# Gated linear-recurrence block and ternary SiLU feed-forward added to the input

A Trainium2 kernel in raw Bass, and a series of changes to it. Each change is traced through the code, then its result is given.

The kernel normalises two sequences of 512 tokens, transposes them on Tensor, and feeds a recurrent branch (convolution, gates, scan) and a ternary-weight gated feed-forward; both are summed in PSUM and added to `x_sb`. Products run on values split into a high and a low part, such as `xt_hi` and `xt_lo`. The ten hidden steps of `HJ` rotate through three PSUM slots and three-entry `silu` and `g` rings: Tensor computes, Scalar applies SiLU, Vector multiplies, Pool subtracts to get the low part. SBUF and PSUM buffers are reused heavily, for example `silu` lies in `w_raw`, `g` in `w13_raw` and the scan states in the slots' banks. Each engine has its own instruction stream, and counting semaphores are all that orders one engine against another.

## The inputs

The reference program's inputs, by name, type and shape:

~~~text
L0_attn_x: float32 [2, 512, 256]
L0_attn_w_y: float32 [256, 256]
L0_attn_b_y: float32 [256]
L0_attn_w_x: float32 [256, 256]
L0_attn_b_x: float32 [256]
L0_attn_conv_w: float32 [4, 256]
L0_attn_conv_b: float32 [256]
L0_attn_a_param: float32 [256]
L0_attn_w_ig: float32 [256, 256]
L0_attn_b_ig: float32 [256]
L0_attn_w_ag: float32 [256, 256]
L0_attn_b_ag: float32 [256]
L0_attn_w_out: float32 [256, 256]
L0_attn_b_out: float32 [256]
L0_ffn_w1: float32 [682, 256]
L0_ffn_w3: float32 [682, 256]
L0_ffn_w2: float32 [256, 682]
~~~

## The kernel

This version passes the check below.

~~~python
from contextlib import ExitStack
import concourse.bass as bass
from concourse import mybir
P = 128
SEQS, SEQ = 2, 512
TOKENS = SEQS * SEQ
D = 256
HIDDEN = 682
TAPS = 4
KC = D // P
TILES = SEQ // P
FULL = HIDDEN // P
TAIL = HIDDEN - FULL * P
HALF = 64
W3_AT = FULL * P + HALF
W13 = W3_AT + HIDDEN
EPS = 1e-5
WARM = 12
WEIGHTS = D * HIDDEN
B_Y, B_X, CONV_B, A_PARAM, B_IG, B_AG, CONV_W = (KC * i for i in range(7))
PARAMS = CONV_W + KC * TAPS
WX, WY, WIG, WAG, WOUT = range(5)
def build(nc: bass.Bass, x, dense, w13t, w2t, params, b_out, out):
    f32, f32r, bf16 = mybir.dt.float32, mybir.dt.float32r, mybir.dt.bfloat16
    ALU, ACT = mybir.AluOpType, mybir.ActivationFunctionType
    x_dram = x.rearrange("(s t p) d -> s p t d", s=SEQS, p=P)
    out_dram = out.rearrange("(s t p) d -> s p t d", s=SEQS, p=P)
    ctx = ExitStack()
    with ctx:
        def sb(name, shape, dt=f32):
            return ctx.enter_context(nc.sbuf_tensor(name, shape, dt))
        def sem(name):
            return ctx.enter_context(nc.semaphore(name))
        x_sb = sb("x_sb", [P, SEQS, TILES, D])
        xn_y = sb("xn_y", [P, SEQS * TILES * D])
        xn = xn_y[:, :].rearrange("p (s t d) -> p s t d", s=SEQS, t=TILES)
        y = xn_y[:, :].rearrange("p (s c n) -> p s c n", s=SEQS, c=KC)
        xt_hi = sb("xt_hi", [P, SEQS, KC, SEQ], f32r)
        xt_lo = sb("xt_lo", [P, SEQS, KC, SEQ], f32r)
        w_raw = sb("w_raw", [P, 5, KC, D])
        w_hi = sb("w_hi", [P, 5, KC, D], f32r)
        w_lo = sb("w_lo", [P, 5, KC, D], f32r)
        w13_raw = sb("w13_raw", [P, KC, W13])
        w13_q = sb("w13_q", [P, KC, W13], f32r)
        below = sb("below", [P, KC, W13], bf16)
        w2_raw = sb("w2_raw", [P, FULL + 1, D])
        w2_q = sb("w2_q", [P, FULL + 1, D], f32r)
        mult = sb("mult", [P, SEQS, KC, SEQ])
        conv = sb("conv", [P, SEQS, KC, SEQ])
        conv_hi = sb("conv_hi", [P, SEQS, KC, SEQ], f32r)
        conv_lo = sb("conv_lo", [P, SEQS, KC, SEQ], f32r)
        tx = sb("tx", [P, SEQS, KC, SEQ])
        ta = sb("ta", [P, SEQS, KC, SEQ])
        g_hi = sb("g_hi", [P, FULL, SEQS, SEQ], f32r)
        g_lo = sb("g_lo", [P, FULL, SEQS, SEQ], f32r)
        hy_hi, hy_lo = conv_hi, conv_lo
        gt = sb("gt", [P, SEQS, SEQ], f32r)
        gt_hi = sb("gt_hi", [P, SEQS, SEQ], f32r)
        RING = 3
        par = sb("par", [P, PARAMS])
        half_b = sb("half_b", [P, 2 * KC])
        a_rate = sb("a_rate", [P, KC])
        sp_e = sb("sp_e", [P, 3, KC])
        b_row = sb("b_row", [1, D])
        b_split = sb("b_split", [1, 2, D], f32r)
        ident = sb("ident", [P, P])
        ones = sb("ones", [P, P])
        stats = sb("stats", [P, SEQS, TILES, 6])
        mv = sb("mv", [P, SEQS, TILES, 2])
        v_eps = sb("v_eps", [P, SEQS, TILES])
        power = sb("power", [P, TILES])
        rstd = sb("rstd", [P, SEQS, TILES])
        b_tap = sb("b_tap", [P, TAPS, KC])
        conv_c = sb("conv_c", [P, TAPS, KC])
        gelu_in = sb("gelu_in", [P, 2])
        abs_sum = sb("abs_sum", [P, 4])
        thr = sb("thr", [P, 2, 2])
        scale = sb("scale", [P, 3])
        thr2 = sb("thr2", [P, 2])
        quarter = sb("quarter", [P, 1])
        s32 = sb("s32", [P, 1])
        w_flat = w_raw[:, :, :, :].rearrange("p m c n -> p (m c n)")
        silu = w_flat[:, 0:RING * SEQ].rearrange("p (r n) -> p r n", r=RING)
        silu_t = below[:, :, :].rearrange("p c n -> p (c n)").bitcast(f32)[:, 0:TOKENS]
        w13_flat = w13_raw[:, :, :].rearrange("p c n -> p (c n)")
        g = w13_flat[:, 0:RING * SEQ].rearrange("p (r n) -> p r n", r=RING)
        slot = [ctx.enter_context(nc.psum_tensor(f"slot{i}", [P, 2, SEQ], f32)) for i in range(4)]
        T_SLOT, X_SLOT, Y_SLOT = (0, 1), (2, 0), (3, 1)
        GX_SLOT, GA_SLOT = (2, 3), (0, 1)
        H_SLOT = ((2, 0, 1, 2, 0), (1, 2, 0, 1, 2))
        TAIL_SLOT = 3
        O_TILES = ((range(0, 2), range(2, 4)), (range(0, 2), range(2, 3), range(3, 4)))
        O_BANK = ((slot[3][:, 0], slot[3][:, 1]), (slot[0][:, 0], slot[0][:, 1], slot[1][:, 0]))
        S_BANK = (slot[1][:, 1], slot[2][:, 0], slot[2][:, 1])
        def state(s, c):
            return S_BANK[(KC * s + c) % len(S_BANK)]
        O_ALL = [(s, i) for s in range(SEQS) for i in range(len(O_TILES[s]))]
        sums13 = slot[3][:, 0, 0:2]
        sum2 = slot[2][:, 0, 0:2]
        WARM_SLOT = 3
        g_t = slot[TAIL_SLOT][:, :, :].rearrange("p s n -> p (s n)")
        halves = (slice(0, SEQ // 2), slice(SEQ // 2, SEQ))
        def xt_bank(s, h):
            return slot[T_SLOT[s]][:, h].rearrange("p (c n) -> p c n", c=KC)
        x_loaded = [sem(f"x_loaded{i}") for i in range(TILES + 2)]
        w_loaded = [sem(f"w_loaded{m}") for m in range(5)]
        w1_loaded, w3_loaded = sem("w1_loaded"), sem("w3_loaded")
        w2_loaded = sem("w2_loaded")
        par_loaded, b_out_loaded = sem("par_loaded"), sem("b_out_loaded")
        gt_pads_set = sem("gt_pads_set")
        b_hi_set, b_split_set, b_placed = sem("b_hi_set"), sem("b_split_set"), sem("b_placed")
        out_stored = sem("out_stored")
        ones_set = sem("ones_set")
        consts_set, ident_set = sem("consts_set"), sem("ident_set")
        quarter_set = sem("quarter_set")
        gaps_set = sem("gaps_set")
        stats_set, mv_set, v_set, rstd_set = sem("stats_set"), sem("mv_set"), sem("v_set"), sem("rstd_set")
        power_set = sem("power_set")
        b_tap_set, conv_c_set = sem("b_tap_set"), sem("conv_c_set")
        xn_set, xt_psum, xt_hi_set, xt_lo_set = sem("xn_set"), sem("xt_psum"), sem("xt_hi_set"), sem("xt_lo_set")
        w_hi_set = sem("w_hi_set")
        w_lo_set = sem("w_lo_set")
        wout_hi_set, wout_lo_set = sem("wout_hi_set"), sem("wout_lo_set")
        g_hi_end_set = sem("g_hi_end_set")
        sp_abs, sp_exp, sp_log, rate_set, half_b_set = (
            sem("sp_abs"), sem("sp_exp"), sem("sp_log"), sem("rate_set"), sem("half_b_set"))
        abs13_set, abs2_set, sum13_psum, sum2_psum = (
            sem("abs13_set"), sem("abs2_set"), sem("sum13_psum"), sem("sum2_psum"))
        thr_set, scale2_set, s2_ready = sem("thr_set"), sem("scale2_set"), sem("s2_ready")
        below_set, w13_q_set, w2_q_set = sem("below_set"), sem("w13_q_set"), sem("w2_q_set")
        xb_psum = sem("xb_psum")
        tap_set, tap_step, conv_set = sem("tap_set"), sem("tap_step"), sem("conv_set")
        conv_hi_set, conv_lo_set = sem("conv_hi_set"), sem("conv_lo_set")
        y_psum, y_set = sem("y_psum"), sem("y_set")
        gx_psum, ga_psum, tx_set, ta_set = sem("gx_psum"), sem("ga_psum"), sem("tx_set"), sem("ta_set")
        a_set, a2_set, a2_act_set, mult_set, mult0_set = sem("a_set"), sem("a2_set"), sem("a2_act_set"), sem("mult_set"), sem("mult0_set")
        nx_step, nx_set, nx1_set = sem("nx_step"), sem("nx_set"), sem("nx1_set")
        a_psum, h_set, hy_set = sem("a_psum"), sem("h_set"), sem("hy_set")
        h_psum, silu_set, g_set, g_hi_set, g_lo_set = (
            sem("h_psum"), sem("silu_set"), sem("g_set"), sem("g_hi_set"), sem("g_lo_set"))
        t_psum, silu_t_set, g_t_set, gt_hi_set, gt_lo_set = (
            sem("t_psum"), sem("silu_t_set"), sem("g_t_set"), sem("gt_hi_set"), sem("gt_lo_set"))
        hy_hi_set, hy_lo_set = sem("hy_hi_set"), sem("hy_lo_set")
        o_psum, o_set = sem("o_psum"), sem("o_set")
        ON_ACT = FULL + 1
        HJ = [(s, j) for s in range(SEQS) for j in range(FULL)]
        def store(queue, n):
            s, i = O_ALL[n]
            queue.wait_ge(o_set, n + 1)
            t = slice(O_TILES[s][i].start, O_TILES[s][i].stop)
            queue.dma_start(out_dram[s][:, t], x_sb[:, s, t]).then_inc(out_stored, 16)
        block = ctx.enter_context(nc.Block())
        @block.sync
        def _(sp):
            def square(m):
                sp.dma_start(w_raw[:, m], dense[m].rearrange("(c p) n -> p c n", p=P)).then_inc(w_loaded[m], 16)
            for i, t in enumerate((slice(0, 1), slice(1, 2), slice(2, TILES))):
                sp.dma_start(x_sb[:, 0, t], x_dram[0][:, t]).then_inc(x_loaded[i], 16)
            square(WX)
            for i in range(2):
                t = slice(i * TILES // 2, (i + 1) * TILES // 2)
                sp.dma_start(x_sb[:, 1, t], x_dram[1][:, t]).then_inc(x_loaded[TILES + i], 16)
            square(WY)
            square(WIG)
            square(WAG)
            w13_dram = w13t.rearrange("(c p) n -> p c n", p=P)
            sp.dma_start(w13_raw[:, :, 0:HIDDEN], w13_dram[:, :, 0:HIDDEN]).then_inc(w1_loaded, 16)
            sp.dma_start(w13_raw[:, :, W3_AT:W13], w13_dram[:, :, HIDDEN:2 * HIDDEN]).then_inc(w3_loaded, 16)
            sp.dma_start(w2_raw[:, 0:FULL], w2t[0:FULL * P].rearrange("(j p) n -> p j n", p=P)).then_inc(w2_loaded, 16)
            sp.wait_ge(gaps_set, 2)
            sp.dma_start(w2_raw[0:TAIL, FULL], w2t[FULL * P:HIDDEN]).then_inc(w2_loaded, 16)
            sp.dma_start(w2_raw[HALF:HALF + TAIL, FULL], w2t[FULL * P:HIDDEN]).then_inc(w2_loaded, 16)
            square(WOUT)
            sp.dma_start(b_row[:, :], b_out.rearrange("(o d) -> o d", o=1)).then_inc(b_out_loaded, 16)
            sp.wait_ge(w2_q_set, 1)
            sp.wait_ge(b_split_set, 1)
            for k in range(2):
                sp.dma_start(w2_q[TAIL + k:TAIL + k + 1, FULL].bitcast(f32), b_split[:, k].bitcast(f32)).then_inc(b_placed, 16)
            for n in (0, 1, 2, 4):
                store(sp, n)
            sp.wait_ge(out_stored, 16 * len(O_ALL))
        @block.gpsimd
        def _(pool):
            nc.gpsimd.memset(ones[:, :], 1.0).then_inc(ones_set, 1)
            nc.gpsimd.memset(ident[:, :], 0.0).then_inc(consts_set, 1)
            nc.gpsimd.memset(w13_raw[:, :, HIDDEN:W3_AT], 0.0).then_inc(gaps_set, 1)
            nc.gpsimd.memset(w2_raw[:, FULL, :], 0.0).then_inc(gaps_set, 1)
            pool.wait_ge(consts_set, 1)
            nc.gpsimd.affine_select(out=ident[:, :], in_=ident[:, :], compare_op=ALU.not_equal, fill=1.0, base=0,
                                    pattern=[[-1, P]], channel_multiplier=1).then_inc(ident_set, 1)
            nc.gpsimd.memset(power[:, :], -0.5).then_inc(power_set, 1)
            nc.gpsimd.memset(abs_sum[:, 3:4], 0.0).then_inc(consts_set, 1)
            pool.wait_ge(gaps_set, 2)
            pool.wait_ge(ident_set, 1)
            pool.wait_ge(power_set, 1)
            pool.wait_ge(consts_set, 2)
            nc.gpsimd.memset(gt[32:HALF].bitcast(f32), 1.0).then_inc(gt_pads_set, 1)
            pool.wait_ge(gt_pads_set, 1)
            def square_hi(m):
                pool.wait_ge(w_loaded[m], 16)
                nc.gpsimd.tensor_copy(w_hi[:, m], w_raw[:, m]).then_inc(w_hi_set, 1)
            def square_lo(m, chunks=range(KC)):
                pool.wait_ge(w_hi_set, m + 1)
                c = slice(chunks.start, chunks.stop)
                nc.gpsimd.tensor_tensor(w_lo[:, m, c], w_raw[:, m, c], w_hi[:, m, c].bitcast(f32), ALU.subtract).then_inc(w_lo_set, len(chunks))
            def rates():
                pool.wait_ge(sp_log, 1)
                nc.gpsimd.tensor_scalar(sp_e[:, 0], par[:, A_PARAM:A_PARAM + KC], 0.0, None, ALU.max).then_inc(rate_set, 1)
                pool.wait_ge(rate_set, 1)
                nc.gpsimd.tensor_tensor(sp_e[:, 1], sp_e[:, 0], sp_e[:, 2], ALU.add).then_inc(rate_set, 1)
                pool.wait_ge(rate_set, 2)
                nc.gpsimd.tensor_scalar(a_rate[:, :], sp_e[:, 1], -4.0, None, ALU.mult).then_inc(rate_set, 1)
            def rstd_of(s, tiles, ready):
                pool.wait_ge(mv_set, TILES * s + tiles.stop)
                nc.gpsimd.tensor_scalar(v_eps[:, s, tiles], mv[:, s, tiles, 1], EPS, None, ALU.add).then_inc(v_set, 1)
                pool.wait_ge(v_set, ready)
                pool.wait_ge(power_set, 1)
                nc.gpsimd.tensor_tensor(rstd[:, s, tiles], v_eps[:, s, tiles], power[:, tiles], ALU.pow).then_inc(rstd_set, 1)
            def tap_biases():
                pool.wait_ge(par_loaded, 16)
                for k in range(TAPS):
                    nc.gpsimd.tensor_tensor(b_tap[:, k], par[:, CONV_W + KC * k:CONV_W + KC * (k + 1)], par[:, B_X:B_X + KC], ALU.mult).then_inc(b_tap_set, 1)
            def tap_sum(i):
                pool.wait_ge(b_tap_set, TAPS)
                if i:
                    pool.wait_ge(conv_c_set, i)
                sum_so_far = conv_c[:, i - 1] if i else par[:, CONV_B:CONV_B + KC]
                nc.gpsimd.tensor_tensor(conv_c[:, i], sum_so_far, b_tap[:, TAPS - 1 - i], ALU.add).then_inc(conv_c_set, 1)
            def half_biases():
                nc.gpsimd.tensor_scalar(half_b[:, :], par[:, B_IG:B_IG + 2 * KC], 0.5, None, ALU.mult).then_inc(half_b_set, 1)
            def lo_of_conv(s, c):
                pool.wait_ge(conv_hi_set, KC * s + c + 1)
                nc.gpsimd.tensor_tensor(conv_lo[:, s, c], conv[:, s, c], conv_hi[:, s, c].bitcast(f32), ALU.subtract).then_inc(conv_lo_set, 1)
            def lo_of_g(n):
                s, j = HJ[n]
                if n < ON_ACT:
                    pool.wait_ge(g_hi_set, n + 1)
                else:
                    pool.wait_ge(g_hi_end_set, n - ON_ACT + 1)
                nc.gpsimd.tensor_tensor(g_lo[:, j, s], g[:, n % RING], g_hi[:, j, s].bitcast(f32), ALU.subtract).then_inc(g_lo_set, 1)
            tap_biases()
            tap_sum(0)
            rstd_of(0, slice(0, TILES // 2), 1)
            rstd_of(0, slice(TILES // 2, TILES), 2)
            for i in range(1, TAPS):
                tap_sum(i)
            pool.wait_ge(xn_set, TILES)
            square_lo(WX)
            square_lo(WY, range(0, 1))
            rstd_of(1, slice(0, TILES // 2), 3)
            rstd_of(1, slice(TILES // 2, TILES), 4)
            pool.wait_ge(xn_set, 2 * TILES)
            square_lo(WY, range(1, KC))
            for m in (WIG, WAG):
                square_hi(m)
                square_lo(m)
            lo_of_conv(0, 0)
            pool.wait_ge(conv_lo_set, 1)
            nc.gpsimd.memset(gt[96:P].bitcast(f32), 0.0).then_inc(gt_pads_set, 1)
            pool.wait_ge(gt_pads_set, 2)
            lo_of_conv(0, 1)
            half_biases()
            lo_of_conv(1, 0)
            rates()
            lo_of_conv(1, 1)
            pool.wait_ge(nx_step, SEQS)
            pool.wait_ge(b_hi_set, 1)
            nc.gpsimd.tensor_tensor(b_split[:, 1], b_row[:, :], b_split[:, 0].bitcast(f32), ALU.subtract).then_inc(b_split_set, 1)
            for n in range(2 * FULL):
                lo_of_g(n)
                if n == 1:
                    pool.wait_ge(wout_hi_set, 1)
                    nc.gpsimd.tensor_tensor(w_lo[:, WOUT], w_raw[:, WOUT], w_hi[:, WOUT].bitcast(f32), ALU.subtract).then_inc(wout_lo_set, 1)
            def gated_products(c):
                pool.wait_ge(mult0_set, 1)
                pool.wait_ge(nx_step, SEQS)
                pool.wait_ge(mult_set, KC + c + 1)
                nc.gpsimd.tensor_tensor(tx[:, 1, c], tx[:, 1, c], mult[:, 1, c], ALU.mult).then_inc(nx1_set, 1)
            for c in range(KC):
                gated_products(c)
            for s in range(SEQS):
                for c in range(KC):
                    pool.wait_ge(hy_hi_set, KC * s + c + 1)
                    nc.gpsimd.tensor_tensor(hy_lo[:, s, c], tx[:, s, c], hy_hi[:, s, c].bitcast(f32), ALU.subtract).then_inc(hy_lo_set, 1)
        @block.scalar
        def _(act):
            act.dma_start(par[:, :], params).then_inc(par_loaded, 16)
            def square_hi(m):
                act.wait_ge(w_loaded[m], 16)
                nc.scalar.activation(w_hi[:, m], w_raw[:, m], ACT.Copy).then_inc(w_hi_set, 1)
            def xt_hi_of(s):
                for h in range(2):
                    act.wait_ge(xt_psum, 2 * s + h + 1)
                    nc.scalar.activation(xt_hi[:, s, :, halves[h]], xt_bank(s, h), ACT.Copy).then_inc(xt_hi_set, 1)
            junk_a = tx[:, :, :, :].rearrange("p s c n -> p (s c n)")
            junk_b = ta[:, :, :, :].rearrange("p s c n -> p (s c n)")
            junk_c = g_hi[:, :, :, :].rearrange("p j s n -> p (j s n)")
            def abs_sum_of(src, chunks, junk, col, done):
                parts, n = src.shape[0], src.shape[-1]
                out = junk[0:parts, 0:chunks * n]
                if chunks > 1:
                    out = out.rearrange("p (c n) -> p c n", c=chunks)
                nc.scalar.activation(out, src, ACT.Abs, accum_out=abs_sum[0:parts, col:col + 1]).then_inc(done, 1)
            act.wait_ge(par_loaded, 16)
            a_par = par[:, A_PARAM:A_PARAM + KC]
            nc.scalar.activation(sp_e[:, 0], a_par, ACT.Abs).then_inc(sp_abs, 1)
            act.wait_ge(sp_abs, 1)
            nc.scalar.activation(sp_e[:, 1], sp_e[:, 0], ACT.Exp, scale=-1.0).then_inc(sp_exp, 1)
            act.wait_ge(sp_exp, 1)
            nc.scalar.activation(sp_e[:, 2], sp_e[:, 1], ACT.Ln, bias=1.0).then_inc(sp_log, 1)
            def newest_tap(s):
                act.wait_ge(conv_c_set, TAPS)
                act.wait_ge(xb_psum, s + 1)
                k = TAPS - 1
                for c in range(KC):
                    nc.scalar.activation(conv[:, s, c, k:], slot[X_SLOT[s]][:, c, k:], ACT.Identity,
                                         scale=par[:, CONV_W + KC * k + c:CONV_W + KC * k + c + 1],
                                         bias=conv_c[:, k, c:c + 1]).then_inc(tap_set, 1)
            def gelu_of(s):
                act.wait_ge(y_psum, s + 1)
                for c in range(KC):
                    nc.scalar.activation(y[:, s, c], slot[Y_SLOT[s]][:, c], ACT.Gelu,
                                         bias=par[:, B_Y + c:B_Y + c + 1]).then_inc(y_set, 1)
            def silu_of(n):
                s, j = HJ[n]
                act.wait_ge(h_psum, n + 1)
                if n >= RING:
                    act.wait_ge(g_set, n - RING + 1)
                if n >= RING + ON_ACT:
                    act.wait_ge(g_hi_end_set, n - RING - ON_ACT + 1)
                nc.scalar.activation(silu[:, n % RING], slot[H_SLOT[s][j]][:, 0], ACT.Silu,
                                     scale=scale[:, 0:1]).then_inc(silu_set, 1)
            def g_hi_of(n):
                s, j = HJ[n]
                act.wait_ge(g_set, n + 1)
                nc.scalar.activation(g_hi[:, j, s], g[:, n % RING], ACT.Copy).then_inc(g_hi_set, 1)
            def tail_hi():
                act.wait_ge(g_t_set, 1)
                nc.scalar.activation(gt_hi[HALF:HALF + TAIL].rearrange("p s n -> p (s n)"), g_t[HALF:HALF + TAIL], ACT.Copy).then_inc(gt_hi_set, 1)
            def tail_hi_moved():
                act.wait_ge(gt_hi_set, 1)
                act.wait_ge(gt_pads_set, 2)
                nc.scalar.activation(gt[0:TAIL], gt_hi[HALF:HALF + TAIL].bitcast(f32), ACT.Copy).then_inc(gt_hi_set, 1)
            def conv_hi_of(s, c):
                act.wait_ge(conv_set, KC * s + c + 1)
                nc.scalar.activation(conv_hi[:, s, c], conv[:, s, c], ACT.Copy).then_inc(conv_hi_set, 1)
            def gate_x(s):
                act.wait_ge(half_b_set, 1)
                act.wait_ge(gx_psum, s + 1)
                for c in range(KC):
                    nc.scalar.activation(tx[:, s, c], slot[GX_SLOT[s]][:, c], ACT.Tanh,
                                         scale=0.5, bias=half_b[:, c:c + 1]).then_inc(tx_set, 1)
            def gate_a(s):
                act.wait_ge(ga_psum, s + 1)
                for c in range(KC):
                    nc.scalar.activation(ta[:, s, c], slot[GA_SLOT[s]][:, c], ACT.Tanh,
                                         scale=0.5, bias=half_b[:, KC + c:KC + c + 1]).then_inc(ta_set, 1)
            def decays(s):
                act.wait_ge(rate_set, 3)
                for c in range(KC):
                    act.wait_ge(ta_set, KC * s + c + 1)
                    nc.scalar.activation(ta[:, s, c], ta[:, s, c], ACT.Exp, scale=a_rate[:, c:c + 1],
                                         bias=a_rate[:, c:c + 1]).then_inc(a_set, 1)
            def mult_of(s, c):
                act.wait_ge(quarter_set, 1)
                if s == 0:
                    act.wait_ge(a2_set, 1)
                else:
                    act.wait_ge(a2_act_set, c + 1)
                if s == 0:
                    act.wait_ge(mult0_set, c + 2)
                dst = mult[:, 1, c] if s else state(0, c)
                nc.scalar.activation(dst[:, 1:], mult[:, s, c, 1:], ACT.Sqrt, scale=-0.25, bias=quarter[:, 0:1]).then_inc(mult_set, 1)
            def square_of(c):
                act.wait_ge(a_set, KC + c + 1)
                nc.scalar.activation(mult[:, 1, c, 1:], ta[:, 1, c, 1:], ACT.Square).then_inc(a2_act_set, 1)
            def hy_hi_of(s, c):
                act.wait_ge(hy_set, KC * s + c + 1)
                act.wait_ge(ga_psum, s + 1)
                nc.scalar.activation(hy_hi[:, s, c], tx[:, s, c], ACT.Copy).then_inc(hy_hi_set, 1)
            square_hi(WX)
            xt_hi_of(0)
            square_hi(WY)
            act.wait_ge(quarter_set, 2)
            nc.scalar.activation(gelu_in[:, 1:2], gelu_in[:, 0:1], ACT.Gelu)
            newest_tap(0)
            xt_hi_of(1)
            act.wait_ge(w1_loaded, 16)
            abs_sum_of(w13_raw[:, :, 0:HIDDEN], KC, junk_a, 0, abs13_set)
            act.wait_ge(w3_loaded, 16)
            abs_sum_of(w13_raw[:, :, W3_AT:W13], KC, junk_b, 1, abs13_set)
            conv_hi_of(0, 0)
            act.wait_ge(w_loaded[WOUT], 16)
            nc.scalar.activation(w_hi[:, WOUT], w_raw[:, WOUT], ACT.Copy).then_inc(wout_hi_set, 1)
            newest_tap(1)
            conv_hi_of(0, 1)
            gelu_of(0)
            act.wait_ge(b_out_loaded, 16)
            nc.scalar.activation(b_split[:, 0], b_row[:, :], ACT.Copy).then_inc(b_hi_set, 1)
            conv_hi_of(1, 0)
            gelu_of(1)
            gate_x(0)
            conv_hi_of(1, 1)
            act.wait_ge(w2_loaded, 48)
            act.wait_ge(consts_set, 2)
            abs_sum_of(w2_raw[:, 0:FULL, :], FULL, junk_c, 2, abs2_set)
            abs_sum_of(w2_raw[0:TAIL, FULL, :], 1, junk_c[:, FULL * D:], 3, abs2_set)
            gate_a(0)
            decays(0)
            gate_x(1)
            gate_a(1)
            decays(1)
            act.wait_ge(w_lo_set, KC * (WIG + 1))
            silu_of(0)
            silu_of(1)
            act.wait_ge(t_psum, 1)
            act.wait_ge(w2_q_set, 1)
            nc.scalar.activation(silu_t[HALF:HALF + TAIL], slot[TAIL_SLOT][0:TAIL].rearrange("p s n -> p (s n)"), ACT.Silu,
                                 scale=scale[0:TAIL, 0:1]).then_inc(silu_t_set, 1)
            g_hi_of(0)
            for n in range(2, 2 * FULL):
                silu_of(n)
                if n <= ON_ACT:
                    g_hi_of(n - 1)
                if n == FULL - 1:
                    tail_hi()
                if n == FULL + 1:
                    tail_hi_moved()
                if n in (FULL + 2, FULL + 3):
                    square_of(n - FULL - 2)
            for s in range(SEQS):
                for c in range(KC):
                    mult_of(s, c)
            act.wait_ge(g_hi_end_set, 2 * FULL - ON_ACT)
            nc.scalar.activation(state(1, 0), ta[:, 1, 0], ACT.Copy).then_inc(a_psum, 1)
            hy_hi_of(0, 0)
            nc.scalar.activation(state(1, 1), ta[:, 1, 1], ACT.Copy).then_inc(a_psum, 1)
            hy_hi_of(0, 1)
            hy_hi_of(1, 0)
            hy_hi_of(1, 1)
            store(act, 3)
        @block.vector
        def _(dve):
            nc.vector.memset(quarter[:, :], 0.25).then_inc(quarter_set, 1)
            nc.vector.memset(mult[:, 1, :, 0:1], 0.5).then_inc(mult0_set, 1)
            nc.vector.memset(gelu_in[:, 0:1], 0.0).then_inc(quarter_set, 1)
            def statistics(s, tiles):
                for t in tiles:
                    nc.vector.bn_stats(stats[:, s, t], x_sb[:, s, t]).then_inc(stats_set, 1)
            def variance(s, tiles):
                for t in tiles:
                    dve.wait_ge(stats_set, TILES * s + t + 1)
                    nc.vector.bn_aggr(mv[:, s, t], stats[:, s, t]).then_inc(mv_set, 1)
            def normalise(s, tiles, ready):
                dve.wait_ge(rstd_set, ready)
                for t in tiles:
                    nc.vector.tensor_scalar(xn[:, s, t], x_sb[:, s, t], mv[:, s, t, 0:1], rstd[:, s, t:t + 1],
                                            ALU.subtract, ALU.mult).then_inc(xn_set, 1)
            def xt_lo_of(s, parts=range(2)):
                for h in parts:
                    dve.wait_ge(xt_hi_set, 2 * s + h + 1)
                    nc.vector.tensor_tensor(xt_lo[:, s, :, halves[h]], xt_bank(s, h), xt_hi[:, s, :, halves[h]].bitcast(f32), ALU.subtract).then_inc(xt_lo_set, 1)
            def threshold_13():
                dve.wait_ge(sum13_psum, 1)
                nc.vector.tensor_scalar(thr[:, 0], sums13, 0.5 / WEIGHTS, None, ALU.mult).then_inc(thr_set, 1)
                nc.vector.tensor_scalar(thr[:, 1], sums13, -0.5 / WEIGHTS, None, ALU.mult).then_inc(thr_set, 1)
                nc.vector.tensor_scalar(scale[:, 0:2], sums13, 1.0 / WEIGHTS, None, ALU.mult).then_inc(thr_set, 1)
            def ternary_13():
                dve.wait_ge(thr_set, 2)
                dve.wait_ge(gaps_set, 1)
                parts = (slice(0, W3_AT), slice(W3_AT, W13))
                for i, cols in enumerate(parts):
                    nc.vector.tensor_scalar(below[:, :, cols], w13_raw[:, :, cols], thr[:, 1, i:i + 1], None, ALU.is_lt).then_inc(below_set, 1)
                for i, cols in enumerate(parts):
                    dve.wait_ge(below_set, i + 1)
                    nc.vector.scalar_tensor_tensor(out=w13_q[:, :, cols], in0=w13_raw[:, :, cols], scalar=thr[:, 0, i:i + 1],
                                                   in1=below[:, :, cols], op0=ALU.is_gt, op1=ALU.subtract).then_inc(w13_q_set, 1)
            def threshold_2():
                dve.wait_ge(sum2_psum, 1)
                nc.vector.tensor_scalar(scale[:, 2:3], sum2[:, 0:1], sum2[:, 1:2], 1.0 / WEIGHTS, ALU.add, ALU.mult).then_inc(s2_ready, 1)
                nc.vector.tensor_scalar(thr2[:, 0:1], sum2[:, 0:1], sum2[:, 1:2], 0.5 / WEIGHTS, ALU.add, ALU.mult).then_inc(s2_ready, 1)
                nc.vector.tensor_scalar(thr2[:, 1:2], sum2[:, 0:1], sum2[:, 1:2], -0.5 / WEIGHTS, ALU.add, ALU.mult).then_inc(s2_ready, 1)
                dve.wait_ge(s2_ready, 1)
                dve.wait_ge(thr_set, 3)
                nc.vector.tensor_tensor(s32[:, :], scale[:, 1:2], scale[:, 2:3], ALU.mult).then_inc(scale2_set, 1)
            def first_columns(s, c):
                dve.wait_ge(conv_c_set, TAPS)
                dve.wait_ge(tap_set, KC * s + c + 1)
                k = TAPS - 1
                nc.vector.scalar_tensor_tensor(
                    out=conv[:, s, c, 0:k], in0=slot[X_SLOT[s]][:, c, 0:k],
                    scalar=par[:, CONV_W + KC * k + c:CONV_W + KC * k + c + 1],
                    in1=conv_c[:, 0:k, c], op0=ALU.mult, op1=ALU.add).then_inc(tap_step, 1)
            def older_taps(s, c):
                step = (TAPS - 1) * (KC * s + c)
                for i in range(1, TAPS):
                    k = TAPS - 1 - i
                    dve.wait_ge(tap_step, step + i)
                    nc.vector.scalar_tensor_tensor(
                        out=conv[:, s, c, i:], in0=slot[X_SLOT[s]][:, c, 0:SEQ - i],
                        scalar=par[:, CONV_W + KC * k + c:CONV_W + KC * k + c + 1],
                        in1=conv[:, s, c, i:], op0=ALU.mult, op1=ALU.add).then_inc(conv_set if i == TAPS - 1 else tap_step, 1)
            def ternary_w2():
                dve.wait_ge(s2_ready, 3)
                dve.wait_ge(w13_q_set, 2)
                b2 = below[:, :, :].rearrange("p c n -> p (c n)")[:, 0:(FULL + 1) * D].rearrange("p (j d) -> p j d", d=D)
                nc.vector.tensor_scalar(b2, w2_raw[:, :, :], thr2[:, 1:2], None, ALU.is_lt).then_inc(below_set, 1)
                dve.wait_ge(below_set, 3)
                nc.vector.scalar_tensor_tensor(out=w2_q[:, :, :], in0=w2_raw[:, :, :], scalar=thr2[:, 0:1], in1=b2,
                                               op0=ALU.is_gt, op1=ALU.subtract).then_inc(w2_q_set, 1)
            def g_of(n):
                s, j = HJ[n]
                if n == 0:
                    dve.wait_ge(scale2_set, 1)
                dve.wait_ge(silu_set, n + 1)
                if n >= RING:
                    dve.wait_ge(g_lo_set, n - RING + 1)
                nc.vector.scalar_tensor_tensor(out=g[:, n % RING], in0=silu[:, n % RING], scalar=s32[:, 0:1],
                                               in1=slot[H_SLOT[s][j]][:, 1], op0=ALU.mult, op1=ALU.mult).then_inc(g_set, 1)
            def g_hi_end(n):
                s, j = HJ[n]
                nc.vector.scalar_tensor_tensor(out=g_hi[:, j, s], in0=silu[:, n % RING], scalar=s32[:, 0:1],
                                               in1=slot[H_SLOT[s][j]][:, 1], op0=ALU.mult, op1=ALU.mult).then_inc(g_hi_end_set, 1)
            def gated_input(s):
                dve.wait_ge(tx_set, KC * (s + 1))
                nc.vector.scalar_tensor_tensor(out=tx[:, s], in0=tx[:, s], scalar=1.0, in1=conv[:, s],
                                               op0=ALU.add, op1=ALU.mult).then_inc(nx_step, 1)
            def squares(s):
                dve.wait_ge(a_set, KC * (s + 1))
                nc.vector.tensor_tensor(mult[:, s, :, 1:], ta[:, s, :, 1:], ta[:, s, :, 1:], ALU.mult).then_inc(a2_set, 1)
            def first_root(s, c):
                nc.vector.memset(state(s, c)[:, 0:1], 0.5).then_inc(mult0_set, 1)
            def gated_products(c):
                dve.wait_ge(nx_step, 1)
                dve.wait_ge(mult_set, c + 1)
                nc.vector.tensor_tensor(state(0, c), tx[:, 0, c], state(0, c), ALU.mult).then_inc(nx_set, 1)
            def scan(s, c):
                if s == 0:
                    dve.wait_ge(nx_set, c + 1)
                    a, nx = ta[:, 0, c], state(0, c)
                else:
                    dve.wait_ge(nx1_set, c + 1)
                    dve.wait_ge(a_psum, c + 1)
                    a, nx = state(1, c), tx[:, 1, c]
                nc.vector.tensor_tensor_scan(state(s, c), a, nx, 0.0, ALU.mult, ALU.add).then_inc(h_set, 1)
            def gated_output(s, c):
                dve.wait_ge(y_set, KC * s + c + 1)
                dve.wait_ge(h_set, KC * s + c + 1)
                nc.vector.tensor_tensor(tx[:, s, c], state(s, c), y[:, s, c], ALU.mult).then_inc(hy_set, 1)
            def output(n):
                s, i = O_ALL[n]
                dve.wait_ge(o_psum, n + 1)
                t = slice(O_TILES[s][i].start, O_TILES[s][i].stop)
                nc.vector.tensor_tensor(x_sb[:, s, t], O_BANK[s][i][:, 0:len(O_TILES[s][i]) * D].rearrange("p (t d) -> p t d", d=D),
                                        x_sb[:, s, t], ALU.add).then_inc(o_set, 1)
            def tail_product():
                dve.wait_ge(silu_t_set, 1)
                nc.vector.scalar_tensor_tensor(out=g_t[HALF:HALF + TAIL], in0=silu_t[HALF:HALF + TAIL], scalar=s32[HALF:HALF + TAIL, 0:1],
                                               in1=slot[TAIL_SLOT][HALF:HALF + TAIL].rearrange("p s n -> p (s n)"),
                                               op0=ALU.mult, op1=ALU.mult).then_inc(g_t_set, 1)
            def tail_lo():
                dve.wait_ge(gt_hi_set, 1)
                nc.vector.tensor_tensor(gt[HALF:HALF + TAIL].rearrange("p s n -> p (s n)"), g_t[HALF:HALF + TAIL],
                                        gt_hi[HALF:HALF + TAIL].rearrange("p s n -> p (s n)").bitcast(f32), ALU.subtract).then_inc(gt_lo_set, 1)
            tile_halves = (range(0, TILES // 2), range(TILES // 2, TILES))
            for i in range(2):
                for t in tile_halves[i]:
                    dve.wait_ge(x_loaded[min(t, 2)], 16)
                    statistics(0, [t])
                variance(0, tile_halves[i])
            for i in range(2):
                normalise(0, tile_halves[i], i + 1)
            xt_lo_of(0, [0])
            dve.wait_ge(x_loaded[TILES], 16)
            statistics(1, [0])
            xt_lo_of(0, [1])
            statistics(1, [1])
            variance(1, tile_halves[0])
            dve.wait_ge(x_loaded[TILES + 1], 16)
            statistics(1, tile_halves[1])
            variance(1, tile_halves[1])
            normalise(1, tile_halves[0], 3)
            first_columns(0, 0)
            normalise(1, tile_halves[1], 4)
            older_taps(0, 0)
            xt_lo_of(1)
            first_columns(0, 1)
            older_taps(0, 1)
            for c in range(KC):
                first_columns(1, c)
                older_taps(1, c)
            threshold_13()
            ternary_13()
            threshold_2()
            gated_input(0)
            ternary_w2()
            squares(0)
            g_of(0)
            g_of(1)
            gated_input(1)
            tail_product()
            for n in range(2, 2 * FULL):
                g_of(n)
                if n == FULL:
                    tail_lo()
                if n >= ON_ACT:
                    g_hi_end(n)
                if n >= 2 * FULL - KC:
                    dve.wait_ge(g_hi_end_set, n - ON_ACT + 1)
                    first_root(0, n - 2 * FULL + KC)
            for s in range(SEQS):
                for c in range(KC):
                    if s == 0:
                        gated_products(c)
                    scan(s, c)
                    gated_output(s, c)
            for n in range(len(O_ALL)):
                output(n)
        @block.tensor
        def _(pe):
            def transposes(s, tiles):
                for t in tiles:
                    pe.wait_ge(xn_set, TILES * s + t + 1)
                    for c in range(KC):
                        mm = nc.tensor.transpose(xt_bank(s, 2 * t // TILES)[:, c, t * P % (SEQ // 2):t * P % (SEQ // 2) + P],
                                                 xn[:, s, t, c * P:(c + 1) * P], ident[:, :])
                    if 2 * (t + 1) % TILES == 0:
                        mm.then_inc(xt_psum, 1)
            def dense_terms(dst, m, terms, first, last, chunk_ready=None, chunks=range(KC)):
                for c in chunks:
                    if chunk_ready:
                        pe.wait_ge(chunk_ready[0], chunk_ready[1] + c)
                    for o in range(KC):
                        for i, (w, v) in enumerate(terms):
                            mm = nc.tensor.matmul(dst[:, o], w[:, m, c, o * P:(o + 1) * P], v[:, c], start=(first and i == 0 and c == 0),
                                                  stop=(last and i == len(terms) - 1 and c == KC - 1))
                return mm
            def dense_product(dst, m, hi, lo, done, hi_ready=None, lo_ready=None, between=None):
                dense_terms(dst, m, [(w_hi, hi), (w_lo, hi)], True, False, hi_ready)
                if between:
                    between()
                dense_terms(dst, m, [(w_hi, lo)], False, True, lo_ready).then_inc(done, 1)
            def hidden(n):
                s, j = HJ[n]
                for o, col in enumerate((j * P, W3_AT + TAIL + j * P)):
                    for c in range(KC):
                        for v in (xt_hi, xt_lo):
                            mm = nc.tensor.matmul(slot[H_SLOT[s][j]][:, o], w13_q[:, c, col:col + P], v[:, s, c],
                                                  start=(c == 0 and v is xt_hi), stop=(c == KC - 1 and v is xt_lo))
                mm.then_inc(h_psum, 1)
            def hidden_tail():
                for s in range(SEQS):
                    for c in range(KC):
                        for v in (xt_hi, xt_lo):
                            mm = nc.tensor.matmul(slot[TAIL_SLOT][:, s], w13_q[:, c, FULL * P:(FULL + 1) * P], v[:, s, c],
                                                  start=(c == 0 and v is xt_hi), stop=(c == KC - 1 and v is xt_lo))
                mm.then_inc(t_psum, 1)
            def out_tile(s, i, t):
                at = (t - O_TILES[s][i].start) * D
                return O_BANK[s][i][:, at:at + D]
            def down(s):
                for j in range(FULL + 1):
                    if j < FULL:
                        pe.wait_ge(g_lo_set, FULL * s + j + 1)
                    else:
                        pe.wait_ge(b_placed, 32)
                    for i, tiles in enumerate(O_TILES[s]):
                        for t in tiles:
                            rows = slice(t * P, (t + 1) * P)
                            parts = (g_hi[:, j], g_lo[:, j]) if j < FULL else (gt,)
                            for k, v in enumerate(parts):
                                nc.tensor.matmul(out_tile(s, i, t), v[:, s, rows], w2_q[:, j], start=(j == 0 and t == tiles.start and k == 0),
                                                 stop=False, skip_group_check=True)
            def project(s, banks):
                for c in range(KC):
                    for k, (v, w, ready) in enumerate(((hy_hi, w_hi, hy_hi_set), (hy_hi, w_lo, hy_hi_set), (hy_lo, w_hi, hy_lo_set))):
                        pe.wait_ge(ready, KC * s + c + 1)
                        for i in banks:
                            for t in O_TILES[s][i]:
                                mm = nc.tensor.matmul(out_tile(s, i, t), v[:, s, c, t * P:(t + 1) * P], w[:, WOUT, c],
                                                      start=False, stop=(c == KC - 1 and k == 2), skip_group_check=True)
                            if c == KC - 1 and k == 2:
                                mm.then_inc(o_psum, 1)
            def warm(count, cols):
                for _ in range(count):
                    nc.tensor.matmul(slot[WARM_SLOT][:, 0, 0:cols], ones[:, :], ones[:, 0:cols], start=True, stop=True)
            first_half, second_half = range(0, TILES // 2), range(TILES // 2, TILES)
            pe.wait_ge(ones_set, 1)
            warm(WARM, P)
            pe.wait_ge(ident_set, 1)
            transposes(0, first_half)
            warm(1, P // 2)
            transposes(0, second_half)
            def sums_of_w13():
                pe.wait_ge(abs13_set, 2)
                pe.wait_ge(y_set, KC)
                nc.tensor.matmul(sums13, ones[:, :], abs_sum[:, 0:2], start=True, stop=True).then_inc(sum13_psum, 1)
            def sum_of_w2():
                pe.wait_ge(abs2_set, 2)
                pe.wait_ge(tx_set, KC)
                nc.tensor.matmul(sum2, ones[:, :], abs_sum[:, 2:4], start=True, stop=True).then_inc(sum2_psum, 1)
            def first_x_terms(weights, part, ready, h):
                pe.wait_ge(ready, h + 1)
                for c in range(KC):
                    for o in range(KC):
                        for w in weights:
                            mm = nc.tensor.matmul(slot[X_SLOT[0]][:, o, halves[h]], w[:, WX, c, o * P:(o + 1) * P],
                                                  part[:, 0, c, halves[h]],
                                                  start=(part is xt_hi and h == 0 and c == 0 and w is w_hi),
                                                  stop=(part is xt_lo and h == 1 and c == KC - 1), skip_group_check=True)
                return mm
            pe.wait_ge(w_hi_set, WX + 1)
            first_x_terms((w_hi,), xt_hi, xt_hi_set, 0)
            first_x_terms((w_hi,), xt_lo, xt_lo_set, 0)
            first_x_terms((w_hi,), xt_hi, xt_hi_set, 1)
            pe.wait_ge(w_lo_set, KC * (WX + 1))
            for h in range(2):
                first_x_terms((w_lo,), xt_hi, xt_hi_set, h)
            first_x_terms((w_hi,), xt_lo, xt_lo_set, 1).then_inc(xb_psum, 1)
            pe.wait_ge(w_hi_set, WY + 1)
            dense_terms(slot[Y_SLOT[0]], WY, [(w_hi, xt_hi[:, 0])], True, False)
            transposes(1, first_half)
            dense_terms(slot[Y_SLOT[0]], WY, [(w_hi, xt_lo[:, 0])], False, False)
            transposes(1, second_half)
            for c in range(KC):
                pe.wait_ge(w_lo_set, KC * WY + c + 1)
                mm = dense_terms(slot[Y_SLOT[0]], WY, [(w_lo, xt_hi[:, 0])], False, True, chunks=[c])
            mm.then_inc(y_psum, 1)
            pe.wait_ge(xt_hi_set, 4)
            dense_terms(slot[X_SLOT[1]], WX, [(w_hi, xt_hi[:, 1]), (w_lo, xt_hi[:, 1])], True, False)
            pe.wait_ge(xt_lo_set, 4)
            dense_terms(slot[X_SLOT[1]], WX, [(w_hi, xt_lo[:, 1])], False, True).then_inc(xb_psum, 1)
            dense_product(slot[Y_SLOT[1]], WY, xt_hi[:, 1], xt_lo[:, 1], y_psum)
            def gate_bank(s, m, slots, o):
                terms = [(w, v, c) for w, v in ((w_hi, conv_hi), (w_lo, conv_hi), (w_hi, conv_lo)) for c in range(KC)]
                for i, (w, v, c) in enumerate(terms):
                    mm = nc.tensor.matmul(slot[slots[s]][:, o], w[:, m, c, o * P:(o + 1) * P], v[:, s, c],
                                          start=(i == 0), stop=(i == len(terms) - 1))
                return mm
            def gate_product(s, m, slots, done, between=None):
                pe.wait_ge(w_lo_set, KC * (m + 1))
                dense_product(slot[slots[s]], m, conv_hi[:, s], conv_lo[:, s], done,
                              (conv_hi_set, KC * s + 1), (conv_lo_set, KC * s + 1), between)
            pe.wait_ge(conv_set, KC)
            gate_product(0, WIG, GX_SLOT, gx_psum)
            sums_of_w13()
            pe.wait_ge(w_lo_set, KC * (WAG + 1))
            for o in range(KC):
                pe.wait_ge(conv_set, KC + o + 1)
                mm = gate_bank(0, WAG, GA_SLOT, o)
            mm.then_inc(ga_psum, 1)
            pe.wait_ge(thr_set, 3)
            gate_product(1, WIG, GX_SLOT, gx_psum, sum_of_w2)
            pe.wait_ge(y_set, 2 * KC)
            gate_product(1, WAG, GA_SLOT, ga_psum)
            pe.wait_ge(w13_q_set, 2)
            pe.wait_ge(s2_ready, 3)
            hidden(0)
            pe.wait_ge(ta_set, KC)
            hidden(1)
            pe.wait_ge(tx_set, 2 * KC)
            hidden_tail()
            pe.wait_ge(ta_set, 2 * KC)
            hidden(2)
            for n in range(3, 2 * FULL):
                pe.wait_ge(g_set, n - 2)
                if n - 2 > ON_ACT:
                    pe.wait_ge(g_hi_end_set, n - 2 - ON_ACT)
                hidden(n)
            pe.wait_ge(w2_q_set, 1)
            pe.wait_ge(gt_hi_set, 2)
            pe.wait_ge(gt_lo_set, 1)
            down(0)
            pe.wait_ge(g_hi_end_set, 2 * FULL - 1 - ON_ACT)
            down(1)
            pe.wait_ge(wout_lo_set, 1)
            project(0, range(len(O_TILES[0])))
            for i in range(len(O_TILES[1])):
                project(1, [i])
def kernel(L0_attn_x, L0_attn_w_y, L0_attn_b_y, L0_attn_w_x, L0_attn_b_x, L0_attn_conv_w, L0_attn_conv_b,
           L0_attn_a_param, L0_attn_w_ig, L0_attn_b_ig, L0_attn_w_ag, L0_attn_b_ag, L0_attn_w_out, L0_attn_b_out,
           L0_ffn_w1, L0_ffn_w3, L0_ffn_w2):
    import numpy as np
    import concourse.bacc as bacc
    from concourse.bass_utils import run_bass_kernel_spmd
    x = np.ascontiguousarray(L0_attn_x)
    w3t = np.asarray(L0_ffn_w3).T
    vectors = [L0_attn_b_y, L0_attn_b_x, L0_attn_conv_b, L0_attn_a_param, L0_attn_b_ig, L0_attn_b_ag, *L0_attn_conv_w]
    arrays = {
        "x": x.reshape(TOKENS, D),
        "dense": np.stack([L0_attn_w_x, L0_attn_w_y, L0_attn_w_ig, L0_attn_w_ag, L0_attn_w_out]),
        "w13t": np.concatenate([np.asarray(L0_ffn_w1).T, w3t[:, FULL * P:], w3t[:, :FULL * P]], axis=1),
        "w2t": np.asarray(L0_ffn_w2).T,
        "params": np.stack(vectors).reshape(len(vectors) * KC, P).T,
        "b_out": np.asarray(L0_attn_b_out),
    }
    arrays = {k: np.ascontiguousarray(v) for k, v in arrays.items()}
    nc = bacc.Bacc("TRN2", target_bir_lowering=False, num_devices=1)
    aps = [nc.dram_tensor(k, v.shape, mybir.dt.from_np(v.dtype), kind="ExternalInput").ap() for k, v in arrays.items()]
    out = nc.dram_tensor("out", (TOKENS, D), mybir.dt.float32, kind="ExternalOutput").ap()
    build(nc, *aps, out)
    result = run_bass_kernel_spmd(nc, [arrays], core_ids=[0])
    return result.results[0]["out"].reshape(x.shape)
~~~

## The check

Each version is built for the chip and then run in the instruction-level simulator with its race detector on. The run must end, and the outputs must be finite and agree with the reference within bounds. A version can fail by a data race (a PSUM bank conflict among them), a semaphore race, a deadlock, NaN or inf, wrong values, a read of memory that it has not written, or a refusal by the build. The simulator fills memory that was never written with NaN and refuses most reads of bytes that still belong to an earlier tile.

## Change 1, to the kernel above

~~~diff
--- before.py
+++ after.py
@@ -259,18 +259,16 @@
             nc.gpsimd.memset(gt[96:P].bitcast(f32), 0.0).then_inc(gt_pads_set, 1)
             pool.wait_ge(gt_pads_set, 2)
             lo_of_conv(0, 1)
+            pool.wait_ge(wout_hi_set, 1)
+            nc.gpsimd.tensor_tensor(w_lo[:, WOUT], w_raw[:, WOUT], w_hi[:, WOUT].bitcast(f32), ALU.subtract).then_inc(wout_lo_set, 1)
             half_biases()
+            rates()
             lo_of_conv(1, 0)
-            rates()
-            lo_of_conv(1, 1)
-            pool.wait_ge(nx_step, SEQS)
             pool.wait_ge(b_hi_set, 1)
             nc.gpsimd.tensor_tensor(b_split[:, 1], b_row[:, :], b_split[:, 0].bitcast(f32), ALU.subtract).then_inc(b_split_set, 1)
+            lo_of_conv(1, 1)
             for n in range(2 * FULL):
                 lo_of_g(n)
-                if n == 1:
-                    pool.wait_ge(wout_hi_set, 1)
-                    nc.gpsimd.tensor_tensor(w_lo[:, WOUT], w_raw[:, WOUT], w_hi[:, WOUT].bitcast(f32), ALU.subtract).then_inc(wout_lo_set, 1)
             def gated_products(c):
                 pool.wait_ge(mult0_set, 1)
                 pool.wait_ge(nx_step, SEQS)
@@ -326,8 +324,6 @@
                 act.wait_ge(h_psum, n + 1)
                 if n >= RING:
                     act.wait_ge(g_set, n - RING + 1)
-                if n >= RING + ON_ACT:
-                    act.wait_ge(g_hi_end_set, n - RING - ON_ACT + 1)
                 nc.scalar.activation(silu[:, n % RING], slot[H_SLOT[s][j]][:, 0], ACT.Silu,
                                      scale=scale[:, 0:1]).then_inc(silu_set, 1)
             def g_hi_of(n):
~~~

The change moves Pool's `w_lo[:, WOUT]` subtraction, `rates()` and the `b_split` subtraction earlier, drops Pool's `nx_step` wait before `b_split`, and removes the `g_hi_end_set` wait from `silu_of`. Two things are to be checked: whether `g_hi_end(6)` has finished reading its `silu` slot before `silu_of(9)` overwrites it, and whether Pool's moved `wout_hi_set` and `b_hi_set` waits are met without needing Pool's later work.

With `RING = 3` and `ON_ACT = 6`, `silu_of(9)` writes `silu` slot 0, last filled for n = 6. Two Vector instructions read that slot: `g_of(6)`, which brings `g_set` to 7, and `g_hi_end(6)`, which brings `g_hi_end_set` to 1. `silu_of(9)` still waits for `g_set` 7 and `h_psum` 10. The tenth `h_psum` count comes from `hidden(9)`, which Tensor issues after `pe.wait_ge(g_hi_end_set, n - 2 - ON_ACT)`, a wait for 1 because 7 > 6. Both reads end before the overwrite.

Scalar raises `wout_hi_set` ahead of `conv_hi_of(0, 1)` and `b_hi_set` ahead of `conv_hi_of(1, 0)`. Pool has waited for those two in `lo_of_conv(0, 1)` and `lo_of_conv(1, 0)` when it reaches the moved waits. On the way Scalar needs `y_psum` 1, which rests on `w_lo_set` 4, counted earlier on Pool. `half_biases()` and `rates()` are first needed by `gate_x(0)` and `decays(0)`, further down Scalar's stream.

The `b_split` subtraction touches only `b_row` and `b_split`, and `gated_products` keeps its own `nx_step` wait.

Verdict: it passes the check.

Result: the version passed the check.

## Change 2, on top of change 1

~~~diff
--- before.py
+++ after.py
@@ -84,6 +84,7 @@
         silu_t = below[:, :, :].rearrange("p c n -> p (c n)").bitcast(f32)[:, 0:TOKENS]
         w13_flat = w13_raw[:, :, :].rearrange("p c n -> p (c n)")
         g = w13_flat[:, 0:RING * SEQ].rearrange("p (r n) -> p r n", r=RING)
+        g_t = w13_flat[:, RING * SEQ:RING * SEQ + TOKENS]
         slot = [ctx.enter_context(nc.psum_tensor(f"slot{i}", [P, 2, SEQ], f32)) for i in range(4)]
         T_SLOT, X_SLOT, Y_SLOT = (0, 1), (2, 0), (3, 1)
         GX_SLOT, GA_SLOT = (2, 3), (0, 1)
@@ -98,7 +99,6 @@
         sums13 = slot[3][:, 0, 0:2]
         sum2 = slot[2][:, 0, 0:2]
         WARM_SLOT = 3
-        g_t = slot[TAIL_SLOT][:, :, :].rearrange("p s n -> p (s n)")
         halves = (slice(0, SEQ // 2), slice(SEQ // 2, SEQ))
         def xt_bank(s, h):
             return slot[T_SLOT[s]][:, h].rearrange("p (c n) -> p c n", c=KC)
@@ -133,7 +133,7 @@
         conv_hi_set, conv_lo_set = sem("conv_hi_set"), sem("conv_lo_set")
         y_psum, y_set = sem("y_psum"), sem("y_set")
         gx_psum, ga_psum, tx_set, ta_set = sem("gx_psum"), sem("ga_psum"), sem("tx_set"), sem("ta_set")
-        a_set, a2_set, a2_act_set, mult_set, mult0_set = sem("a_set"), sem("a2_set"), sem("a2_act_set"), sem("mult_set"), sem("mult0_set")
+        a_set, a2_set, mult_set, mult0_set = sem("a_set"), sem("a2_set"), sem("mult_set"), sem("mult0_set")
         nx_step, nx_set, nx1_set = sem("nx_step"), sem("nx_set"), sem("nx1_set")
         a_psum, h_set, hy_set = sem("a_psum"), sem("h_set"), sem("hy_set")
         h_psum, silu_set, g_set, g_hi_set, g_lo_set = (
@@ -142,7 +142,7 @@
             sem("t_psum"), sem("silu_t_set"), sem("g_t_set"), sem("gt_hi_set"), sem("gt_lo_set"))
         hy_hi_set, hy_lo_set = sem("hy_hi_set"), sem("hy_lo_set")
         o_psum, o_set = sem("o_psum"), sem("o_set")
-        ON_ACT = FULL + 1
+        ON_ACT = 2 * FULL - 2
         HJ = [(s, j) for s in range(SEQS) for j in range(FULL)]
         def store(queue, n):
             s, i = O_ALL[n]
@@ -154,8 +154,8 @@
         def _(sp):
             def square(m):
                 sp.dma_start(w_raw[:, m], dense[m].rearrange("(c p) n -> p c n", p=P)).then_inc(w_loaded[m], 16)
-            for i, t in enumerate((slice(0, 1), slice(1, 2), slice(2, TILES))):
-                sp.dma_start(x_sb[:, 0, t], x_dram[0][:, t]).then_inc(x_loaded[i], 16)
+            for t in range(TILES):
+                sp.dma_start(x_sb[:, 0, t], x_dram[0][:, t]).then_inc(x_loaded[t], 16)
             square(WX)
             for i in range(2):
                 t = slice(i * TILES // 2, (i + 1) * TILES // 2)
@@ -330,13 +330,10 @@
                 s, j = HJ[n]
                 act.wait_ge(g_set, n + 1)
                 nc.scalar.activation(g_hi[:, j, s], g[:, n % RING], ACT.Copy).then_inc(g_hi_set, 1)
-            def tail_hi():
+            def tail_hi(dst):
                 act.wait_ge(g_t_set, 1)
-                nc.scalar.activation(gt_hi[HALF:HALF + TAIL].rearrange("p s n -> p (s n)"), g_t[HALF:HALF + TAIL], ACT.Copy).then_inc(gt_hi_set, 1)
-            def tail_hi_moved():
-                act.wait_ge(gt_hi_set, 1)
                 act.wait_ge(gt_pads_set, 2)
-                nc.scalar.activation(gt[0:TAIL], gt_hi[HALF:HALF + TAIL].bitcast(f32), ACT.Copy).then_inc(gt_hi_set, 1)
+                nc.scalar.activation(dst.rearrange("p s n -> p (s n)"), g_t[HALF:HALF + TAIL], ACT.Copy).then_inc(gt_hi_set, 1)
             def conv_hi_of(s, c):
                 act.wait_ge(conv_set, KC * s + c + 1)
                 nc.scalar.activation(conv_hi[:, s, c], conv[:, s, c], ACT.Copy).then_inc(conv_hi_set, 1)
@@ -359,17 +356,11 @@
                                          bias=a_rate[:, c:c + 1]).then_inc(a_set, 1)
             def mult_of(s, c):
                 act.wait_ge(quarter_set, 1)
-                if s == 0:
-                    act.wait_ge(a2_set, 1)
-                else:
-                    act.wait_ge(a2_act_set, c + 1)
+                act.wait_ge(a2_set, s + 1)
                 if s == 0:
                     act.wait_ge(mult0_set, c + 2)
                 dst = mult[:, 1, c] if s else state(0, c)
                 nc.scalar.activation(dst[:, 1:], mult[:, s, c, 1:], ACT.Sqrt, scale=-0.25, bias=quarter[:, 0:1]).then_inc(mult_set, 1)
-            def square_of(c):
-                act.wait_ge(a_set, KC + c + 1)
-                nc.scalar.activation(mult[:, 1, c, 1:], ta[:, 1, c, 1:], ACT.Square).then_inc(a2_act_set, 1)
             def hy_hi_of(s, c):
                 act.wait_ge(hy_set, KC * s + c + 1)
                 act.wait_ge(ga_psum, s + 1)
@@ -419,15 +410,13 @@
                 if n <= ON_ACT:
                     g_hi_of(n - 1)
                 if n == FULL - 1:
-                    tail_hi()
-                if n == FULL + 1:
-                    tail_hi_moved()
-                if n in (FULL + 2, FULL + 3):
-                    square_of(n - FULL - 2)
+                    tail_hi(gt_hi[HALF:HALF + TAIL])
+                if n == FULL + 2:
+                    tail_hi(gt[0:TAIL])
             for s in range(SEQS):
                 for c in range(KC):
                     mult_of(s, c)
-            act.wait_ge(g_hi_end_set, 2 * FULL - ON_ACT)
+            act.wait_ge(g_hi_end_set, 2)
             nc.scalar.activation(state(1, 0), ta[:, 1, 0], ACT.Copy).then_inc(a_psum, 1)
             hy_hi_of(0, 0)
             nc.scalar.activation(state(1, 1), ta[:, 1, 1], ACT.Copy).then_inc(a_psum, 1)
@@ -561,7 +550,7 @@
             tile_halves = (range(0, TILES // 2), range(TILES // 2, TILES))
             for i in range(2):
                 for t in tile_halves[i]:
-                    dve.wait_ge(x_loaded[min(t, 2)], 16)
+                    dve.wait_ge(x_loaded[t], 16)
                     statistics(0, [t])
                 variance(0, tile_halves[i])
             for i in range(2):
@@ -589,21 +578,22 @@
             ternary_13()
             threshold_2()
             gated_input(0)
+            gated_input(1)
             ternary_w2()
             squares(0)
+            squares(1)
             g_of(0)
             g_of(1)
-            gated_input(1)
             tail_product()
-            for n in range(2, 2 * FULL):
+            for n in range(2, ON_ACT):
                 g_of(n)
                 if n == FULL:
                     tail_lo()
-                if n >= ON_ACT:
-                    g_hi_end(n)
-                if n >= 2 * FULL - KC:
-                    dve.wait_ge(g_hi_end_set, n - ON_ACT + 1)
-                    first_root(0, n - 2 * FULL + KC)
+            for n in range(ON_ACT, 2 * FULL):
+                g_of(n)
+                g_hi_end(n)
+                dve.wait_ge(g_hi_end_set, n - ON_ACT + 1)
+                first_root(0, n - ON_ACT)
             for s in range(SEQS):
                 for c in range(KC):
                     if s == 0:
~~~

The change moves `g_t` from PSUM into `w13_flat`, replaces `square_of` with `squares(1)` on Vector, raises `ON_ACT`, and splits the first x loads by tile. Two things are to be checked: whether every read of `w13_raw` under the new `g_t` is finished before `tail_product` writes there, and whether `squares(1)` gets its `a_set` count without needing any later Vector work.

`g_t` is columns 1536 to 2559 of the 2772 in `w13_flat`; `g` ends where it starts. `w13_raw` is read by Scalar's two absolute sums and by the four passes of `ternary_13`. The sums raise `abs13_set` to 2, `sums_of_w13` waits for that, and `threshold_13` waits for `sum13_psum`. Each second pass waits for its first through `below_set` and then raises `w13_q_set`. Tensor waits for `w13_q_set` 2 before `hidden_tail`, whose `t_psum` leads through `silu_t_set` to `tail_product`. No read is open when it writes.

`squares(1)` waits for `a_set` 4, two counts each from `decays(0)` and `decays(1)`, both ahead of `silu_of(0)` on Scalar. `decays(1)` needs `ga_psum` 2 from `gate_product(1, WAG, GA_SLOT, ga_psum)`, which Tensor issues before `hidden(0)`. The latest Vector work behind that is the convolution and `threshold_13()`, both ahead of `squares(1)`. `a2_set` reaches 2, as `mult_of(1, c)` requires.

With `ON_ACT` 8, `g_hi_set` reaches 8 and `g_hi_end_set` 2, matching their waits, and each tile's `statistics` waits for its own `x_loaded[t]`.

Verdict: it passes the check.

Result: the version passed the check.

## Change 3, to the kernel above

~~~diff
--- before.py
+++ after.py
@@ -593,21 +593,22 @@
             ternary_13()
             threshold_2()
             gated_input(0)
+            gated_input(1)
             ternary_w2()
             squares(0)
+            squares(1)
             g_of(0)
             g_of(1)
-            gated_input(1)
             tail_product()
-            for n in range(2, 2 * FULL):
+            for n in range(2, ON_ACT):
                 g_of(n)
                 if n == FULL:
                     tail_lo()
-                if n >= ON_ACT:
-                    g_hi_end(n)
-                if n >= 2 * FULL - KC:
-                    dve.wait_ge(g_hi_end_set, n - ON_ACT + 1)
-                    first_root(0, n - 2 * FULL + KC)
+            for n in range(ON_ACT, 2 * FULL):
+                g_of(n)
+                g_hi_end(n)
+                dve.wait_ge(g_hi_end_set, n - ON_ACT + 1)
+                first_root(0, n - ON_ACT)
             for s in range(SEQS):
                 for c in range(KC):
                     if s == 0:
~~~

The change moves `gated_input(1)` earlier, adds `squares(1)`, and splits Vector's `g_of` loop at `ON_ACT`, calling `first_root(0, n - ON_ACT)` in each later step. Two things are to be checked: whether each `first_root` memset falls in a `state` bank that `hidden` and `g_of` no longer use, and whether `squares(1)` and `square_of` write `mult[:, 1]` in a fixed order before `mult_of` reads it.

`ON_ACT` is 6, so the second loop runs n = 6 to 9 and calls `first_root(0, 0)` at n = 6. `state(0, 0)` is `slot[1][:, 1]`. `H_SLOT` gives slot 1 to `hidden(8)` as well, whose o = 1 matmuls write that bank. `hidden(8)` waits only for `g_set` 6, supplied by `g_of(5)` in the first loop. At n = 6 Vector has waited for `silu_set` 7 and, behind it, `h_psum` 7, which orders it after `hidden(6)` and no later matmul; `g_hi_end_set` is its own count. The memset and `hidden(8)` are unordered on one bank, which the Trainium skill, "PSUM — Partial Sum Buffer", says the hardware does not arbitrate. At n = 7 `first_root(0, 1)` meets `hidden(9)` on `slot[2][:, 0]` in the same way, one step later.

`squares(1)` precedes `g_of(0)` on Vector, a strict FIFO. `square_of(0)` follows `silu_of(7)` on Scalar, which waits for `g_set` 5 from `g_of(4)`. `mult_of(1, c)` then waits for `a2_act_set`. The writes to `mult[:, 1]` are ordered; the unordered bank in slot 1 is the race.

Verdict: it fails with a data race.

Result: the version failed with a data race.

~~~text
PsumBankConflict: PSUM bank conflict (core 0): DVE WRITE(slot1) and the earlier PE WRITE(slot1) both use PSUM bank 3, partitions 0-31, and nothing orders them: the earlier instruction is PE instruction #219 and engine DVE is only synchronized with PE instructions through #203. Two engines may not access one 2048-byte PSUM bank within the same 32-partition quadrant at the same time, reads included and whether or not their bytes overlap (here partitions 0-127 on PE and 0-127 on DVE): the bank is one single-ported RAM per partition and the hardware does not arbitrate. On trn2 the NEFF runs to completion and NRT reports TRAINIUM_NC_ERROR_TYPE_PSUM_COLLISION (NRT_EXEC_COMPLETED_WITH_ERR, code 1004), a colliding read can return corrupted data and a colliding Activation or DVE write is mostly dropped; measured for every pairing of a PE write, an Activation read or write and a DVE read or write in one block, clean across quadrants and across banks. Order the two with a semaphore wait, or put them on different banks. (neuron-cc's scheduler fences such pairs, in a pass concourse does not run; Tile serializes the accesses to each PSUM bank.)
[cut]
~~~

## Change 4, on top of change 2

~~~diff
--- before.py
+++ after.py
@@ -190,12 +190,6 @@
                                     pattern=[[-1, P]], channel_multiplier=1).then_inc(ident_set, 1)
             nc.gpsimd.memset(power[:, :], -0.5).then_inc(power_set, 1)
             nc.gpsimd.memset(abs_sum[:, 3:4], 0.0).then_inc(consts_set, 1)
-            pool.wait_ge(gaps_set, 2)
-            pool.wait_ge(ident_set, 1)
-            pool.wait_ge(power_set, 1)
-            pool.wait_ge(consts_set, 2)
-            nc.gpsimd.memset(gt[32:HALF].bitcast(f32), 1.0).then_inc(gt_pads_set, 1)
-            pool.wait_ge(gt_pads_set, 1)
             def square_hi(m):
                 pool.wait_ge(w_loaded[m], 16)
                 nc.gpsimd.tensor_copy(w_hi[:, m], w_raw[:, m]).then_inc(w_hi_set, 1)
@@ -228,15 +222,15 @@
                 nc.gpsimd.tensor_tensor(conv_c[:, i], sum_so_far, b_tap[:, TAPS - 1 - i], ALU.add).then_inc(conv_c_set, 1)
             def half_biases():
                 nc.gpsimd.tensor_scalar(half_b[:, :], par[:, B_IG:B_IG + 2 * KC], 0.5, None, ALU.mult).then_inc(half_b_set, 1)
+            def gt_pads(rows, value, chunk):
+                pool.wait_ge(conv_lo_set, chunk)
+                nc.gpsimd.memset(gt[rows].bitcast(f32), value).then_inc(gt_pads_set, 1)
             def lo_of_conv(s, c):
                 pool.wait_ge(conv_hi_set, KC * s + c + 1)
                 nc.gpsimd.tensor_tensor(conv_lo[:, s, c], conv[:, s, c], conv_hi[:, s, c].bitcast(f32), ALU.subtract).then_inc(conv_lo_set, 1)
             def lo_of_g(n):
                 s, j = HJ[n]
-                if n < ON_ACT:
-                    pool.wait_ge(g_hi_set, n + 1)
-                else:
-                    pool.wait_ge(g_hi_end_set, n - ON_ACT + 1)
+                pool.wait_ge(g_hi_set, n + 1)
                 nc.gpsimd.tensor_tensor(g_lo[:, j, s], g[:, n % RING], g_hi[:, j, s].bitcast(f32), ALU.subtract).then_inc(g_lo_set, 1)
             tap_biases()
             tap_sum(0)
@@ -246,7 +240,6 @@
                 tap_sum(i)
             pool.wait_ge(xn_set, TILES)
             square_lo(WX)
-            square_lo(WY, range(0, 1))
             rstd_of(1, slice(0, TILES // 2), 3)
             rstd_of(1, slice(TILES // 2, TILES), 4)
             pool.wait_ge(xn_set, 2 * TILES)
@@ -649,6 +642,8 @@
                     if j < FULL:
                         pe.wait_ge(g_lo_set, FULL * s + j + 1)
                     else:
+                        pe.wait_ge(gt_hi_set, 2)
+                        pe.wait_ge(gt_lo_set, 1)
                         pe.wait_ge(b_placed, 32)
                     for i, tiles in enumerate(O_TILES[s]):
                         for t in tiles:
@@ -748,16 +743,24 @@
             hidden_tail()
             pe.wait_ge(ta_set, 2 * KC)
             hidden(2)
-            for n in range(3, 2 * FULL):
-                pe.wait_ge(g_set, n - 2)
-                if n - 2 > ON_ACT:
-                    pe.wait_ge(g_hi_end_set, n - 2 - ON_ACT)
-                hidden(n)
+            pe.wait_ge(g_set, 1)
+            hidden(3)
+            pe.wait_ge(g_set, 2)
+            hidden(4)
+            pe.wait_ge(g_set, 3)
+            hidden(5)
+            pe.wait_ge(g_set, 4)
+            hidden(6)
+            pe.wait_ge(g_set, 5)
+            hidden(7)
+            pe.wait_ge(g_set, 6)
+            hidden(8)
+            pe.wait_ge(g_set, 7)
+            hidden(9)
             pe.wait_ge(w2_q_set, 1)
-            pe.wait_ge(gt_hi_set, 2)
-            pe.wait_ge(gt_lo_set, 1)
+            pe.wait_ge(g_t_set, 1)
             down(0)
-            pe.wait_ge(g_hi_end_set, 2 * FULL - 1 - ON_ACT)
+            pe.wait_ge(g_hi_end_set, 1)
             down(1)
             pe.wait_ge(wout_lo_set, 1)
             project(0, range(len(O_TILES[0])))
~~~

The change removes Pool's early `gt` memset and waits, defines `gt_pads`, drops one `square_lo(WY)` call, simplifies the `lo_of_g` wait, and rearranges Tensor's waits around `hidden` and `down`. Two things are to be checked: whether `gt[32:HALF]` is still written and `gt_pads_set` reaches 2, and whether all of `w_lo[:, WY]` is written and `w_lo_set` reaches each count waited for.

`gt_pads` is defined but no line calls it. The one `gt` memset that still runs is `gt[96:P]`, so rows 42 to 63 of `gt` get no value and `gt_pads_set` stops at 1. Pool's own `pool.wait_ge(gt_pads_set, 2)`, behind `lo_of_conv(0, 0)`, can never be met. `lo_of_g` is a further fault: it waits for `g_hi_set` up to 10, and Scalar gives 8.

`square_lo(WX)` brings `w_lo_set` to 2. The only remaining `WY` call is `square_lo(WY, range(1, KC))`, which writes chunk 1 and brings the count to 3. Chunk 0 of `w_lo[:, WY]` is never written. Tensor's loop for `Y_SLOT[0]` waits for `KC * WY + c + 1`, which is 3 at c = 0. Chunk 1's increment satisfies it, and the matmul reads `w_lo[:, WY, 0]`.

That count comes from Pool before its `gt_pads_set` wait, and the wait becomes a deadlock only once no engine can go on. The matmul gets there first and reads memory of `w_lo` that nothing has written.

Verdict: it reads memory that it has not written, or goes out of bounds.

Result: the version read memory that it had not written, or went out of bounds.

~~~text
RuntimeError: Attempt to read data for sbuf tensor w_lo (id: 12) accessed memory that's uninitialized
~~~
